# A change to a kernel

A Trainium2 kernel in raw Bass. Each change is traced through the code before it is run; then its result is given, and at the end why.

## The inputs

From the reference program:

~~~python
kernel_name = 'mk_metaformer_d2_conv_nchw512_r2_2c0a2f'
~~~

The reference program's inputs, by name, type and shape:

~~~text
x: float32 [4, 256, 32, 32]
L0_conv_norm_g: float32 [256]
L0_conv_norm_b: float32 [256]
L0_conv_in_proj_w: float32 [256, 64]
L0_conv_conv_w: float32 [128, 4]
L0_conv_conv_b: float32 [128]
L0_conv_x_proj_w: float32 [36, 128]
L0_conv_dt_proj_w: float32 [128, 4]
L0_conv_dt_proj_b: float32 [128]
L0_conv_A_log: float32 [128, 16]
L0_conv_D_param: float32 [128]
L0_conv_out_proj_w: float32 [64, 128]
L0_conv_proj_w: float32 [256, 256]
L0_conv_proj_b: float32 [256]
L0_conv_skip_scale: float32 [1]
L0_ffn_kernel: float32 [256, 256]
L0_ffn_bias: float32 [256]
L0_ffn_input_scale: float32 [1]
L0_ffn_kernel_scale: float32 [1]
L0_ffn_output_grad_scale: float32 [1]
L1_conv_gn_gamma: float32 [256]
L1_conv_gn_beta: float32 [256]
L1_conv_wq: float32 [256, 256]
L1_conv_bq: float32 [256]
L1_conv_wk: float32 [256, 256]
L1_conv_bk: float32 [256]
L1_conv_wv: float32 [256, 256]
L1_conv_bv: float32 [256]
L1_conv_wp: float32 [256, 256]
L1_conv_bp: float32 [256]
L1_ffn_gate_w: float32 [8, 256]
L1_ffn_w1: float32 [8, 1024, 256]
L1_ffn_b1: float32 [8, 1024]
L1_ffn_w2: float32 [8, 256, 1024]
L1_ffn_b2: float32 [8, 256]
~~~

## The kernel

This version passes the check below. Parts that the changes do not touch are left out, as marked.

~~~python
import math
from collections import namedtuple
from contextlib import ExitStack
import concourse.bass as bass
from concourse import mybir
F32 = mybir.dt.float32
BF16 = mybir.dt.bfloat16
U32 = mybir.dt.uint32
ALU = mybir.AluOpType
ACT = mybir.ActivationFunctionType
AX_X = mybir.AxisListType.X
P = 128
B, C, L = 4, 256, 1024
CT = C // P
NH = 2
HL = L // NH
NC = 4
DM = C // NC
DI = 128
NS = 16
# ... lines 21 to 27 left out
NB = L // P
E = 8
HID = 1024
# ... lines 31 to 39 left out
SERIES_TOP = ((LOG_CUBIC[0] * LOG_SERIES + LOG_CUBIC[1]) * LOG_SERIES + LOG_CUBIC[2]) * LOG_SERIES
LOG_SCALE = 1.0 / (1.0 + LOG_SERIES)
# ... lines 42 to 47 stand in the diff
TOK = B * L
# ... lines 49 to 55 stand in the diff
    return i % NS in TURNED_DRIVES[i // NS]
def turned_drives(i):
# ... lines 58 to 88 left out
ROUTING_CONSTANTS = (("iota_e", [P, NG_, E]), ("iota_p", [P, P]), ("iota_u", [P, UNITS]), ("token", [P, 2, NG_, 2]),
                     ("empty", [P, NT]), ("before", [P, P]))
# ... lines 91 to 97 stand in the diff
        def sem(name):
            return ctx.enter_context(nc.semaphore(name))
# ... lines 100 to 112 left out
        psum = ctx.enter_context(nc.psum_tensor("psum", [P, 8, 512], F32))
        ident = sb("ident", [P, P])
# ... lines 115 to 117 left out
        proj_w = sb("proj_w", [P, CT, C])
# ... lines 119 to 160 left out
        dt_w = shared(DI)
# ... lines 162 to 176 left out
        XC = shared(NC, L)
# ... lines 178 to 186 left out
        X = shared(NB, C)
# ... lines 188 to 230 left out
        decays = [psum[:, 2 * k:2 * k + 2, :].rearrange("p h n -> p (h n)") for k in range(2)]
        op = psum[:, 2:4, :]
# ... lines 233 to 239 stand in the diff
        fold_dve = sem("fold_dve"); fold_pe = sem("fold_pe")
# ... lines 241 to 243 left out
        xi_ready = sem("xi_ready"); xc_done = sem("xc_done"); z_ready = sem("z_ready"); sz_done = sem("sz_done")
        dtp_ready = sem("dtp_ready"); bcp_ready = sem("bcp_ready")
        sp_abs = sem("sp_abs"); sp_exp = sem("sp_exp"); sp_ln = sem("sp_ln"); sp_log = sem("sp_log"); sp_relu = sem("sp_relu"); sp_sq = sem("sp_sq"); sp_step = sem("sp_step")
# ... lines 247 to 258 left out
        val_done = sem("val_done"); q_step = sem("q_step"); qt_ready = sem("qt_ready"); qc_done = sem("qc_done")
# ... lines 260 to 265 left out
        qk_rows_ready = sem("qk_rows_ready"); qk_rows_done = sem("qk_rows_done")
# ... lines 267 to 273 stand in the diff
        first_loads = [
            (ident[:, :], t["c_ident"]), (cols[:, :], t["cols"]), (in_w[0:DM, :], t["in_wT"]), (in_w[DM:P, :], t["in_wT"]),
# ... lines 276 to 288 left out
        def _(sp):
# ... lines 290 to 293 left out
            def store_x3(b):
                sp.wait_ge(x3_done, (b + 1) * 4)
                sp.dma_start(out[0:TOK, :].rearrange("(b n p) c -> b p n c", n=NB, p=P)[b], X2[:, :, :]).then_inc(stored, 16)
            def store_tm(b):
                sp.wait_ge(tm_done, (b + 1) * NB)
                sp.dma_start(xm_rows.rearrange("(b n p) c -> b p n c", n=NB, p=P)[b], TM).then_inc(stored, 16)
            def store_bc(b):
                sp.wait_ge(brow_ready, b + 1)
                sp.dma_start(bc_rows[bass.ds(b, 1)].rearrange("o n l -> (o n) l"), BCF).then_inc(brow_stored, 16)
# ... lines 303 to 308 left out
            def load_b(b, i):
# ... lines 310 to 318 left out
                sp.dma_start(B_REP[k], row.broadcast_to((P, L))).then_inc(b_loaded[k], 16)
            def load_c(b, i):
# ... lines 321 to 326 left out
                sp.dma_start(c_rep(q), row.broadcast_to((P, L))).then_inc(c_loaded_rows[q % 2], 16)
# ... lines 328 to 332 left out
            for name, _ in ROUTING_CONSTANTS:
                sp.dma_start(routing[name][:], t["c_" + name]).then_inc(c_loaded, 16)
# ... lines 335 to 349 left out
            with sp.Fori(1, B) as b:
# ... lines 351 to 358 left out
                for i in range(4, NI + 2):
# ... lines 360 to 363 left out
                    if i == NEXT_AT:
                        sp.wait_ge(stored, b * 32)
# ... lines 366 to 376 left out
            sp.wait_ge(ym_done, B * NC)
# ... lines 378 to 381 left out
            sp.wait_ge(x1_done, B * NB)
            sp.dma_start(W2[:, E - 1, :, :], t["w2T"][E - 1]).then_inc(experts_loaded, 16)
# ... lines 384 to 390 stand in the diff
        def _(pe):
            def mm(o, lhsT, rhs, start, stop, **k):
                return nc.tensor.matmul(o, lhsT, rhs, start=start, stop=stop, **k)
            def turn(o, src):
                return nc.tensor.transpose(o, src, ident[:, :])
            def xhat_turn(b, c):
                pe.wait_ge(xhat_done, b * NB + NB)
                for n in range(NB):
# ... lines 399 to 405 stand in the diff
                for k in range(TAPS):
                    o = PAD - TAPS + 1 + k + h * HL
                    for u in range(2):
                        q = slice(DM * u, DM * u + DM)
                        i = mm(psum[:, 4 + 2 * u + h, :], conv_in_w[q, k, :], XN[q, j, o:o + HL], k == 0,
                               k == TAPS - 1)
                        if k == TAPS - 1:
                            i.then_inc(xi_ready, 1)
            def dt_linear(b, c):
                pe.wait_ge(xc_done, (b * NC + c // 2 * 2) * NH + (4 if c else 3))
# ... lines 416 to 423 stand in the diff
                               skip_group_check=True)
                i.then_inc(bcp_ready, 1)
            def bc_minus(b, q):
                pe.wait_ge(bc_part, b * 3 + q + 1)
                pe.wait_ge(brow_ready, b + 1)
                for h in range(NH):
                    i = mm(psum[:, 6 + h, :], minus_b[:, :], BC_PARTS[q][:, h * HL:(h + 1) * HL], False, q == 1,
                           skip_group_check=True)
                i.then_inc(bc_rest, 1)
            def bc_turn(b):
                pe.wait_ge(sp_relu, (b + 1) * NC)
                pe.wait_ge(brow_ready, b + 1)
                for n in range(NB):
                    i = turn(psum[:, 4 + n // 4, (n % 4) * P:(n % 4 + 1) * P], BCF[:, n * P:(n + 1) * P])
                i.then_inc(tok_turned, 1)
            def z_pair(b, j):
# ... lines 440 to 442 left out
                for h in range(NH):
                    if j:
                        pe.wait_ge(sz_done, b * NC * NH + 2 * h + 2)
# ... lines 446 to 493 left out
            def ffn(p, h):
                pe.wait_ge(qc_done, p * 2 + h + 1)
                for k in (2 * h, 2 * h + 1):
                    for n in (2 * k, 2 * k + 1):
                        at = psum[:, k, (n % 2) * C:(n % 2 + 1) * C]
# ... lines 499 to 521 left out
            def group_var(p):
                pe.wait_ge(g_step, p * 5 + 2)
                pe.wait_ge(gram_done, p * 3 + 3)
                mm(psum[:, 0, 0:2], group_w[:, :], g_sq, True, True).then_inc(g_var_ready, 1)
# ... lines 526 to 546 left out
            def attend(p):
# ... lines 548 to 559 left out
                mm(psum[:, 0, 0:C], ones_row, bp_row, False, True).then_inc(fb_ready, 1)
            def out_linear(p, ks):
                pe.wait_ge(f_done, p * 4 + 4)
                for k in ks:
                    bank = PO_BANKS[k]
# ... lines 565 to 570 left out
                    i.then_inc(po_ready, 1)
            def tm_turn(p, h):
                pe.wait_ge(x3_done, p * 4 + (2 + 2 * h))
# ... lines 574 to 577 left out
            def gate(p):
                for h in range(NH):
                    pe.wait_ge(xmt_done, p * 2 + h + 1)
# ... lines 581 to 585 left out
            def start(b):
# ... lines 587 to 615 stand in the diff
                ffn(p, 0)
                q_turn(p, 1)
                if go_on:
# ... lines 619 to 643 left out
                if go_on:
                    z_pair(b, 0)
                tm_turn(p, 0)
# ... lines 647 to 652 stand in the diff
                def read_done(i):
# ... lines 654 to 732 left out
            mm(psum[:, 3, 0:DI], xproj_dt[:, :], dtw[:, :], True, True).then_inc(prep_pe, 1)
# ... lines 734 to 740 left out
        def _(act):
# ... lines 742 to 769 left out
            def silu_x(b, j):
                for h in range(NH):
                    for u in range(2):
# ... lines 773 to 781 stand in the diff
            def bc_part_of(b, q):
                if q:
                    act.wait_ge(bc_rest, b * 2 + q)
                nc.scalar.activation(halves(BC_PARTS[q]), psum[:, 6:8, :], ACT.Copy).then_inc(bc_part, 1)
            def read_bc(b):
                act.wait_ge(bcp_ready, b + 1)
                nc.scalar.activation(halves(BCF), psum[:, 6:8, :], ACT.Copy).then_inc(brow_ready, 1)
                bc_part_of(b, 0)
            def bc_tokens(b):
                act.wait_ge(tok_turned, b * (NC + 1) + 1)
                at = psum[:, 4:6, :].rearrange("p g (n c k) -> p (g n) c k", n=4, c=NC)[:, :, :, 0:NS]
                nc.scalar.activation(B_TOK, at, ACT.Copy).then_inc(tok_copied, 1)
            def exp_of(b, c):
                n = b * NC + c
                e = DT[:, c, :]
                act.wait_ge(sp_abs, n + 1)
                nc.scalar.activation(e, e, ACT.Exp, scale=-1.0).then_inc(sp_exp, 1)
                act.wait_ge(sp_exp, n + 1)
                nc.scalar.activation(log_tile(c), e, ACT.Ln, scale=LOG_SCALE, bias=log_shift[:, :]).then_inc(sp_log, 1)
            def logs_of(b, c):
                n = b * NC + c
                if c >= 2:
                    act.wait_ge(sp_step, b * (NC * SP_STEPS) + ((c - 1) * SP_STEPS))
                nc.scalar.activation(square_tile(c), DT[:, c, :], ACT.Square, scale=SERIES_SCALE,
                                     bias=series_shift[:, :]).then_inc(sp_sq, 1)
                act.wait_ge(sp_log, n + 1)
                nc.scalar.activation(log_tile(c), log_tile(c), ACT.Relu).then_inc(sp_ln, 1)
            def silu_z(b, j):
# ... lines 810 to 813 left out
                for h in range(NH):
                    for u in range(2):
                        act.wait_ge(z_ready, (b * NC + 2 * j) * NH + 2 * h + u + 1)
# ... lines 817 to 830 left out
            def token_norm(k, p, h, dst, src, signal):
                act.wait_ge(rs_done[k], p * NRS[k] + (h + 1) * (NRS[k] // 2))
                for n in range(4 * h, 4 * h + 4):
                    nc.scalar.activation(dst[:, n, 0:C], src[:, n, :], ACT.Identity, scale=token_rs[:, k, n:n + 1],
                                         bias=token_nb[:, k, n:n + 1]).then_inc(signal, 1)
# ... lines 836 to 840 left out
            def q_copy(p, h):
                act.wait_ge(qt_ready, p * 2 + h + 1)
                nc.scalar.activation(QBC[:, :, h * HL:(h + 1) * HL], psum[:, 2 * h:2 * h + 2, :], ACT.Copy).then_inc(qc_done, 1)
# ... lines 844 to 873 left out
            def tm_copy(p, h):
                act.wait_ge(tm_turned, p * 2 + h + 1)
                nc.scalar.activation(XMT[:, :, h * HL:(h + 1) * HL], psum[:, TM_BANKS[h]:TM_BANKS[h] + 2, :],
                                     ACT.Copy).then_inc(xmt_done, 1)
            def start(b):
# ... lines 879 to 882 left out
                    first_square(b, n)
# ... lines 884 to 914 stand in the diff
                    affine(b, 0)
                    affine(b, 1)
                for h in range(NH):
                    token_sqrt(0, p, h, eps5[:, :])
                for h in range(NH):
                    token_sqrt(1, p, h, scal[:, 7:8])
                    token_norm(1, p, h, VAL, X1, val_done)
                if go_on:
                    silu_x(b, 0)
# ... lines 924 to 933 stand in the diff
                nc.scalar.preload_act_table_set(EXP_LN)
                if go_on:
                    exp_of(b, 0)
# ... lines 937 to 943 left out
                hc_copy(p, 1)
# ... lines 945 to 954 stand in the diff
                    for c in range(2, NC):
                        exp_of(b, c)
# ... lines 957 to 970 left out
            def scans(b, after):
                def decay(i):
                    c, s = i // NS, i % NS
                    if i == 0 and after:
                        act.wait_ge(xmt_done, b * 2)
# ... lines 976 to 991 left out
                def scale_blocks(i):
# ... lines 993 to 996 left out
                    done = sum(n for at, n in behind.items() if at < i)
# ... lines 998 to 1007 left out
                for i in range(NI):
# ... lines 1009 to 1023 left out
                        first_square(b + 1, n)
                    if k == 2 and n == 0:
# ... lines 1026 to 1031 stand in the diff
            scans(0, False)
            with act.Fori(1, B) as b:
# ... lines 1034 to 1037 left out
        def _(pool):
# ... lines 1039 to 1044 left out
            def steps_of_dt(b, c):
                pool.wait_ge(sp_relu, b * NC + c + 1)
                pool.wait_ge(sp_step, b * (NC * SP_STEPS) + (c * SP_STEPS + SP_STEPS))
                nc.gpsimd.tensor_tensor(DT[:, c, :], DTX[:, c, :], log_tile(c), ALU.add).then_inc(dt_done, 1)
                pool.wait_ge(xc_done, b * (NC * NH) + (c * NH + (NH if c % 2 else NH + 1)))
                pool.wait_ge(dt_done, b * NC + (c + 1))
                nc.gpsimd.tensor_tensor(DTX[:, c, :], DT[:, c, :], XC[:, c, :], ALU.mult).then_inc(dtx_done, 1)
# ... lines 1052 to 1113 left out
        def _(dve):
# ... lines 1115 to 1135 left out
            def log1p(b, c):
                n = b * NC + c
                t, log = square_tile(c), log_tile(c)
                dve.wait_ge(sp_sq, n + 1)
                v.scalar_tensor_tensor(t, t, SERIES_REST, DT[:, c, :], ALU.add, ALU.mult).then_inc(sp_step, 1)
                dve.wait_ge(sp_step, n * SP_STEPS + 1)
                dve.wait_ge(sp_ln, n + 1)
                v.scalar_tensor_tensor(log, t, SERIES_TOP, log, ALU.min, ALU.add).then_inc(sp_step, 1)
                dve.wait_ge(sp_step, n * SP_STEPS + 2)
# ... lines 1145 to 1152 left out
            def rstd(k, p, h):
                m = slice(4 * h, 4 * h + 4)
                done = p * NRS[k] + h * (NRS[k] // 2)
# ... lines 1156 to 1192 left out
            def quantize(p, h):
                m = slice(4 * h, 4 * h + 4)
                val, mag = VAL[:, m, :], MAG[:, m, :]
                done = [p * 10 + 5 * h, 0]
                def step(i):
                    done[1] += 1
                    i.then_inc(q_step, 1)
                    dve.wait_ge(q_step, done[0] + done[1])
# ... lines 1201 to 1277 left out
            def out_weight(p):
                for c in range(CT):
                    dve.wait_ge(f_ready, p * 2 + c + 1)
                    at, off = slice(c * P, c * P + P), slice((1 - c) * P, (1 - c) * P + P)
# ... lines 1282 to 1320 left out
            def route(p):
# ... lines 1322 to 1324 left out
            def between(p, b):
                go_on = b is not None
# ... lines 1327 to 1347 left out
            def scans(b):
# ... lines 1349 to 1374 left out
                def last_chunk():
                    c, p0 = NC - 1, DM * ((NC - 1) % 2)
                    for h in range(NH):
                        at = slice(h * HL, (h + 1) * HL)
# ... lines 1379 to 1385 left out
                    for h in range(NH):
                        at = slice(h * HL, (h + 1) * HL)
# ... lines 1388 to 1453 left out
            for c in range(CT):
                fold(v.tensor_copy(NBR[:, c, :], NBB[:, c:c + 1].broadcast_to((P, P))))
            assert folds[0] == FOLD_NBR
# ... lines 1457 to 1462 stand in the diff
            assert folds[0] == FOLD_WG
# ... lines 1464 to 1468 left out
            fold(v.tensor_tensor(proj_w[:, :, :], proj_w[:, :, :], psum[:, 2, 0:C].unsqueeze(1).broadcast_to((P, CT, C)),
                                 ALU.subtract))
# ... lines 1471 to 1477 stand in the diff
                between(b - 1, b)
                scans(b)
            between(B - 1, None)
PREP_EPS, PREP_DVE, PREP_ALL = 6, 11, 11 + 3 + 2 + 6 + 5 + 1
# ... lines 1482 to 1486 left out
PO_BANKS = (2, 3, 1, 0)
TM_BANKS = (2, 0)
NRS = (2, 4, 4)
def lay_out(inp):
# ... lines 1491 to 1542 left out
    a["c_iota_u"] = np.ascontiguousarray(np.broadcast_to(first, (P, UNITS)))
    blocks = P * np.arange(NG_, dtype=np.float32)[None, :] + TOK * np.arange(1, 3, dtype=np.float32)[:, None]
    a["c_token"] = np.ascontiguousarray(np.stack([np.broadcast_to(blocks, (P, 2, NG_)),
# ... lines 1546 to 1552 stand in the diff
        def sem(name):
            return ctx.enter_context(nc.semaphore(name))
        psum = ctx.enter_context(nc.psum_tensor("psum_moe", [P, 8, 512], F32))
        iota_e, iota_p, iota_u, token, empty, before = (routing[name] for name, _ in ROUTING_CONSTANTS)
        ident = sb("m_ident", [P, P])
        b1 = sb("b1", [P, E, HB])
        b2 = sb("b2", [P, E, C])
        ones = sb("ones", [P, P])
# ... lines 1561 to 1573 stand in the diff
        STARTS = sb("starts", [P, 2, E])
        TEC = sb("tec", [P, UNITS, 2 * E])
        TEF = sb("tef", [P, UNITS])
        TEI = sb("tei", [P, UNITS], U32)
        TE = sb("te", [P, UNITS], mybir.dt.int32)
        ROWF = sb("rowf", [P, NT])
        EMPTY = sb("empty_row", [P, NT])
        ROW, TAB, GIX, SCAT = (sb(n, [P, NT], U32) for n in ("row", "tab", "gix", "scat"))
# ... lines 1582 to 1593 stand in the diff
        route = sem("route"); route_exp = sem("route_exp"); rank_ready = sem("rank_ready")
        onehot_ready = sem("onehot_ready"); onehot_used = sem("onehot_used"); onehot_tile = sem("onehot_tile")
        tab_step = sem("tab_step"); tab_done = sem("tab_done")
        gates_turned = sem("gates_turned"); gates_copied = sem("gates_copied"); gates_stored = sem("gates_stored")
# ... lines 1598 to 1602 left out
        C_ALL = 16 * len(consts)
        def width(u):
            return 2 if not isinstance(u, int) or u < PAIRS else 1
        def first_tile(u):
            return 2 * u if not isinstance(u, int) or u < PAIRS else u + PAIRS
# ... lines 1608 to 1612 left out
        def _(sp):
            for d, s in consts:
                sp.dma_start(d, s).then_inc(c_loaded, 16)
            sp.wait_ge(gates_copied, 1)
            sp.dma_start(gate_rows.rearrange("(a p) o -> a (p o)", p=P), P21T[:, :]).then_inc(gates_stored, 16)
            sp.wait_ge(gates_stored, 16)
            sp.wait_ge(added, NT * 16)
        @block.gpsimd
        def _(pool):
            def gather(tile):
                k = slots(tile)
                if tile >= 4:
                    pool.wait_ge(t1_ready, (tile // 2 if tile < 2 * PAIRS else tile - PAIRS) - 1)
                pool.indirect_dma_start(XG[:, k, :], None, xm_rows,
                                        bass.IndirectOffsetOnAxis(ap=TAB[:, tile:tile + 1], axis=0)).then_inc(xg_ready[k], 16)
            def gather_gate(tile):
                pool.indirect_dma_start(PS[:, tile:tile + 1], None, gate_rows,
                                        bass.IndirectOffsetOnAxis(ap=GIX[:, tile:tile + 1], axis=0)).then_inc(
                                            gate_there[slots(tile)], 16)
            def scatter_add(tile):
                pool.wait_ge(y_done, tile + 1)
                if tile:
# ... lines 1635 to 1648 stand in the diff
                    if j < width(u):
                        scatter_add(first_tile(u) + j)
                    if u + 4 < UNITS and j < width(u + 4):
                        gather(first_tile(u + 4) + j)
                        gather_gate(first_tile(u + 4) + j)
        @block.tensor
# ... lines 1655 to 1676 stand in the diff
                if not isinstance(u, int) or u >= 2:
                    pe.wait_ge(xgt_done, u - 1)
                for j in range(width(u)):
# ... lines 1680 to 1683 left out
            def up(u, k):
                w = width(u) * P
                pe.wait_ge(w1_copied, u + 1)
                pe.wait_ge(xgt_done, u + 1)
                for h in range(NH):
                    if not isinstance(u, int) or u:
                        pe.wait_ge(gelu_done, u * 2 + (h - 1))
                    for q in range(4):
                        for c in range(CT):
                            m = mm(psum[:, 2 * h + q // 2, (q % 2) * 2 * P:(q % 2) * 2 * P + w],
                                   W1S[:, k, c, (4 * h + q) * P:(4 * h + q + 1) * P], XGT[:, k, c, 0:w],
                                   c == 0, c == CT - 1)
                    m.then_inc(m1_ready, 1)
            def down(u, k):
                e = pe.value_load(TE[0:1, bass.ds(u, 1)], min_val=0, max_val=E - 1)
                if not isinstance(u, int) or u:
                    pe.wait_ge(y_biased, first_tile(u))
                pe.wait_ge(gelu_done, u * 2 + 2)
                for j in range(width(u)):
                    for q in range(HB):
# ... lines 1704 to 1714 stand in the diff
                down(u - 1, (k + 1) % 2)
# ... lines 1716 to 1725 left out
            down(UNITS - 1, (UNITS - 1) % 2)
        @block.scalar
# ... lines 1728 to 1733 stand in the diff
                w = width(u) * P
                e = act.value_load(TE[0:1, bass.ds(u, 1)], min_val=0, max_val=E - 1)
                if not isinstance(u, int) or u >= 2:
                    act.wait_ge(m2_ready, first_tile(u - 1) if isinstance(u, int) else u * 2 - 2)
# ... lines 1738 to 1752 left out
        def _(dve):
            v = nc.vector
            done = [0]
            def step(i):
                done[0] += 1
                i.then_inc(route, 1)
                dve.wait_ge(route, done[0])
# ... lines 1760 to 1773 left out
            step(v.scalar_tensor_tensor(LG2[:, :, :], OH1[:, :, :], -3.0e38, logits[:, :, :], ALU.mult, ALU.add))
            best(LG2[:, :, :], M2[:, :], OH2[:, :, :])
            step(v.tensor_tensor(DIF[:, :], M2[:, :], M1[:, :], ALU.subtract))
# ... lines 1777 to 1782 stand in the diff
            def flat(x):
# ... lines 1784 to 1808 left out
            for j, oh in enumerate((OH1, OH2)):
                step(v.tensor_tensor(EQ[:, :, :], oh[:, :, :], POS[:, :, :], ALU.mult))
                step(v.tensor_reduce(SLF[:, :], EQ[:, :, :], AX_X, ALU.add))
                step(v.tensor_copy(SLOT[:, j, :], SLF[:, :]))
            step(v.tensor_scalar(LO_I[:, :, :], SLOT[:, :, :], P - 1, None, ALU.bitwise_and))
# ... lines 1814 to 1847 stand in the diff
                table[0] += 1
# ... lines 1849 to 1852 left out
            v.tensor_scalar(TAB[:, :], ROW[:, :], TOK - 1, None, ALU.bitwise_and).then_inc(tab_done, 1)
            dve.wait_ge(tab_done, 1)
            v.tensor_scalar(GIX[:, :], ROW[:, :], 2 * TOK - 1, None, ALU.bitwise_and)
            table_step(v.tensor_copy(ROWF[:, :], ROW[:, :]))
# ... lines 1857 to 1862 stand in the diff
                v.tensor_copy(XGT[:, k, :, 0:w], psum[:, 6 + k, :].rearrange("p (c m) -> p c m", c=CT)[:, :, 0:w]).then_inc(xgt_done, 1)
            def copy_weights(u, k):
                e = dve.value_load(TE[0:1, bass.ds(u, 1)], min_val=0, max_val=E - 1)
                if not isinstance(u, int) or u >= 2:
                    dve.wait_ge(m1_ready, u * 2 - 2)
                v.tensor_copy(W1S[:, k, :, :].unsqueeze(1), W1[:, bass.ds(e, 1), :, :]).then_inc(w1_copied, 1)
            def result(u, j, there, free):
# ... lines 1870 to 1877 left out
                dve.wait_ge(gate_there[there[1]], there[2])
# ... lines 1879 to 1885 stand in the diff
            rows_turned(2, 0)
# ... lines 1887 to 1906 left out
def kernel(**inputs):
# ... lines 1908 to 1914 left out
    xm_rows = nc.dram_tensor("xm_rows", (B * L, C), F32).ap()
    gate_rows = nc.dram_tensor("gate_rows", (2 * TOK, 1), F32).ap()
    bc_rows = nc.dram_tensor("bc_rows", (B, P, L), F32).ap()
    with ExitStack() as ctx:
# ... lines 1919 to 1926 stand in the diff
~~~

## The check

Each version is built for the chip and then run in the instruction-level simulator with its race detector on. The run must end, and the outputs must be finite and agree with the reference within bounds. A version can fail by a data race, a semaphore race, a deadlock, NaN or inf, wrong values, a read of memory that it has not written, or a refusal by the build. The simulator fills memory that was never written with NaN and refuses most reads of bytes that still belong to an earlier tile. The race detector takes semaphore waits and drains, with what follows from them, as order. Queue order serves between TensorE's matmuls and transposes, except in the row-tile case below; on another engine it does not order a compute instruction's write after an earlier compute instruction's read, whatever the distance. It also counts as data races, when nothing orders them, two engines on one PSUM bank and 32-partition quadrant, reads included; two matmuls from different row tiles of one tiling mode into one bank and quadrant; and two Pool instructions in which different Q7 cores both read or both write the same 16 partitions, the cores being counted from each operand's start partition. A wait on an engine's compute instruction covers its earlier compute instructions. Most reads of SBUF or PSUM bytes last written under another tensor's name are refused, padding included.

## Change 1, to the kernel above

~~~diff
--- before.py
+++ after.py
@@ -42,6 +42,8 @@
 SP_STEPS = 2
 EXP_LN = "natural_log_exp_and_others"
 SQRT = "sqrt_and_others"
+SILU = "silu_and_others"
+GELU = "gelu_and_others"
 ROUND_AT = 1.5 * 2.0 ** 20
 NG_ = B * NB
 NT = 2 * B * L // P + E - 1
@@ -49,7 +51,7 @@
 PAIRS = 32
 UNITS = PAIRS + NT - 2 * PAIRS
 OUT_ROWS = TOK + 2 * P
-R_DIF, R_CHOSEN, R_ALL = 14, 15, 56
+R_DIF, R_CHOSEN, R_PLACES, R_ALL = 14, 15, 51, 58
 def on_pool(i):
     return i % NS in POOL_READS[i // NS]
 def is_turned(i):
@@ -91,7 +93,7 @@
 def expert_weights(experts):
     return (experts[:, 0:E * CT * HID].rearrange("p (e c h) -> p e c h", e=E, c=CT),
             experts[:, E * CT * HID:EXPERT_FLOATS].rearrange("p (e k c) -> p e k c", e=E, k=HB))
-def build_front(nc, t, out, xm_rows, bc_rows, logits, routing, experts):
+def build_front(nc, t, out, xm_rows, bc_rows, logits, routing, experts, stored):
     with ExitStack() as ctx:
         def sb(name, shape, dt=F32):
             return ctx.enter_context(nc.sbuf_tensor(f"{name}_sb", shape, dt))
@@ -233,7 +235,7 @@
         crep = psum[:, 4:6, :]
         ysum = psum[:, 6:8, :]
         TURNED = (4, 6)
-        DT_BANK = (4, 6, 6, 4)
+        DT_BANK, FIRST_DT_BANK = (4, 6, 6, 4), (4, 6, 4, 4)
         S_BANKS = (2, 3)
         w_first = sem("w_first"); w_rest = sem("w_rest"); c_loaded = sem("c_loaded"); experts_loaded = sem("experts_loaded")
         prep_dve = sem("prep_dve"); prep_act = sem("prep_act"); prep_pe = sem("prep_pe")
@@ -267,7 +269,7 @@
         sc_ready = sem("sc_ready"); sm_step = sem("sm_step"); sm_exp = sem("sm_exp"); sm_rec = sem("sm_rec")
         att_done = sem("att_done"); pa_ready = sem("pa_ready"); pa_done = sem("pa_done")
         f_ready = sem("f_ready"); f_done = sem("f_done"); fb_ready = sem("fb_ready"); fb_sum = sem("fb_sum"); fb_done = sem("fb_done")
-        po_ready = sem("po_ready"); x3_done = sem("x3_done"); stored = sem("stored")
+        po_ready = sem("po_ready"); x3_done = sem("x3_done")
         tm_done = sem("tm_done"); log_done = sem("log_done"); tm_turned = sem("tm_turned"); xmt_done = sem("xmt_done")
         gate_ready = sem("gate_ready"); gate_done = sem("gate_done")
         block = ctx.enter_context(nc.Block())
@@ -384,7 +386,6 @@
             store_x3(B - 1)
             store_tm(B - 1)
             sp.wait_ge(experts_loaded, 2 * E * 16)
-            sp.wait_ge(stored, B * 32)
             sp.wait_ge(next_loaded, (B + 1) * 16)
             sp.wait_ge(c_loaded, 16 * len(ROUTING_CONSTANTS))
         @block.tensor
@@ -399,7 +400,9 @@
                     i = turn(psum[:, TURNED[c] + n // 4, (n % 4) * P:(n % 4 + 1) * P], X2[:, n, c * P:(c + 1) * P])
                 i.then_inc(xh_turned, 1)
             def conv_pair(b, j, h):
-                if j:
+                if j and isinstance(b, int):
+                    pe.wait_ge(xc_done, b * NC * NH + 2 * h + 2)
+                elif j:
                     pe.wait_ge(sp_relu, b * NC + 2)
                 else:
                     pe.wait_ge(x_aff, b * CT + CT)
@@ -416,8 +419,17 @@
                 for h in range(NH):
                     i = mm(psum[:, DT_BANK[c] + h, :], dt_w[:, :], XC[:, c, h * HL:(h + 1) * HL], True, True)
                 i.then_inc(dtp_ready, 1)
+            def first_dt_linear(b, c):
+                if c < 2:
+                    pe.wait_ge(xc_done, (b * NC + 2) * NH + (3 + c))
+                else:
+                    pe.wait_ge(sp_relu, b * NC + (1 if c == 2 else 3))
+                bank = FIRST_DT_BANK[c]
+                for h in range(NH):
+                    i = mm(psum[:, bank + h, :], dt_w[:, :], XC[:, c, h * HL:(h + 1) * HL], True, True)
+                i.then_inc(dtp_ready, 1)
             def bc_linear(b):
-                pe.wait_ge(sp_relu, b * NC + 3)
+                pe.wait_ge(sp_relu, b * NC + (2 if isinstance(b, int) else 3))
                 for h in range(NH):
                     for c in range(NC):
                         i = mm(psum[32 * c:32 * c + 32, 6 + h, :], bc_w[:, :], XC[:, c, h * HL:(h + 1) * HL], True, False,
@@ -587,29 +599,35 @@
                 xhat_turn(b, 0)
                 xhat_turn(b, 1)
                 pe.wait_ge(prep_dve, PREP_DVE)
-                conv_pair(b, 0, 0)
-                conv_pair(b, 0, 1)
-                dt_linear(b, 0)
-                dt_linear(b, 1)
+                for j in range(2):
+                    conv_pair(b, j, 0)
+                    conv_pair(b, j, 1)
+                first_dt_linear(b, 0)
+                first_dt_linear(b, 1)
+                first_dt_linear(b, 2)
+                bc_linear(b)
+                first_dt_linear(b, 3)
+                bc_minus(b, 0)
+                bc_turn(b)
                 fold_weights()
-                conv_pair(b, 1, 0)
-                conv_pair(b, 1, 1)
+                bc_minus(b, 1)
                 fold_mean()
-                dt_linear(b, 2)
-                dt_linear(b, 3)
-                bc_linear(b)
-                bc_turn(b)
-                bc_minus(b, 0)
-                bc_minus(b, 1)
                 z_pair(b, 0)
                 z_pair(b, 1)
                 pe.wait_ge(fold_dve, FOLD_DVE)
+            def keep_warm(signal, counts, columns):
+                for k in counts:
+                    pe.wait_ge(signal, k)
+                    mm(psum[:, 7, 0:columns], ident[:, :], proj_w[:, 0, 0:columns], True, True)
             def between(p, b):
                 go_on = b is not None
                 proj(p)
                 if go_on:
                     conv_pair(b, 0, 0)
                     conv_pair(b, 0, 1)
+                if not go_on:
+                    keep_warm(val_done, [p * NB + n + 1 for n in range(4)], P)
+                    keep_warm(q_step, [p * 10 + n + 1 for n in range(4)], C)
                 q_turn(p, 0)
                 if go_on:
                     dt_linear(b, 0)
@@ -647,6 +665,8 @@
                 tm_turn(p, 1)
                 if go_on:
                     z_pair(b, 1)
+                else:
+                    keep_warm(xmt_done, [p * 2 + 1] * 4, P)
                 gate(p)
             def scans(b):
                 pe.wait_ge(sz_done, (b + 1) * NC * NH)
@@ -773,9 +793,9 @@
                         act.wait_ge(xi_ready, (b * NC + 2 * j) * NH + 2 * h + u + 1)
                         nc.scalar.activation(XC[:, 2 * j + u, h * HL:(h + 1) * HL], psum[:, 4 + 2 * u + h, :], ACT.Silu,
                                              bias=dcols[:, 0:1]).then_inc(xc_done, 1)
-            def read_dt(b, c):
+            def read_dt(b, c, banks):
                 n = b * NC + c
-                at = psum[:, DT_BANK[c]:DT_BANK[c] + 2, :]
+                at = psum[:, banks[c]:banks[c] + 2, :]
                 act.wait_ge(dtp_ready, n + 1)
                 nc.scalar.activation(halves(DT[:, c, :]), at, ACT.Abs, bias=dcols[:, 1:2]).then_inc(sp_abs, 1)
                 nc.scalar.activation(halves(DTX[:, c, :]), at, ACT.Relu, bias=dcols[:, 1:2]).then_inc(sp_relu, 1)
@@ -884,31 +904,31 @@
                 first_std(b)
                 for n in range(NB):
                     first_norm(b, n)
+                nc.scalar.preload_act_table_set(SILU)
                 act.wait_ge(w_first, W_FIRST)
                 affine(b, 0)
                 affine(b, 1)
+                silu_x(b, 0)
+                silu_x(b, 1)
+                for c in range(NC - 1):
+                    read_dt(b, c, FIRST_DT_BANK)
+                read_bc(b)
+                read_dt(b, NC - 1, FIRST_DT_BANK)
+                nc.scalar.preload_act_table_set(EXP_LN)
                 act.wait_ge(w_rest, W_REST)
                 nc.scalar.activation(a_neg[:, :], alog[:, :], ACT.Exp).then_inc(prep_act, 1)
-                silu_x(b, 0)
-                read_dt(b, 0)
-                read_dt(b, 1)
-                nc.scalar.preload_act_table_set(EXP_LN)
-                for c in range(2):
+                for c in range(NC):
                     exp_of(b, c)
+                    if c == 0:
+                        act.wait_ge(prep_dve, PREP_ALL)
+                        bc_tokens(b)
+                    if c < 2:
+                        bc_part_of(b, c + 1)
                     logs_of(b, c)
-                silu_x(b, 1)
-                read_dt(b, 2)
-                read_dt(b, 3)
-                read_bc(b)
-                nc.scalar.preload_act_table_set(EXP_LN)
-                for c in range(2, NC):
-                    exp_of(b, c)
-                    logs_of(b, c)
-                    if c == 2:
-                        bc_tokens(b)
-                    bc_part_of(b, c - 1)
+                nc.scalar.preload_act_table_set(SILU)
                 silu_z(b, 0)
                 silu_z(b, 1)
+                nc.scalar.preload_act_table_set(EXP_LN)
             def between(p, b):
                 go_on = b is not None
                 if go_on:
@@ -924,10 +944,10 @@
                 q_copy(p, 0)
                 nc.scalar.preload_act_table_set(SQRT)
                 if go_on:
-                    read_dt(b, 0)
+                    read_dt(b, 0, DT_BANK)
                 q_copy(p, 1)
                 if go_on:
-                    read_dt(b, 1)
+                    read_dt(b, 1, DT_BANK)
                 for h in range(NH):
                     token_sqrt(2, p, h, eps6[:, :])
                     token_norm(2, p, h, XT, X2, h_done)
@@ -945,10 +965,10 @@
                 scores(p)
                 if go_on:
                     logs_of(b, 1)
-                    read_dt(b, 2)
+                    read_dt(b, 2, DT_BANK)
                 softmax(p)
                 if go_on:
-                    read_dt(b, 3)
+                    read_dt(b, 3, DT_BANK)
                 attend(p)
                 if go_on:
                     read_bc(b)
@@ -1026,6 +1046,7 @@
                         first_std(b + 1)
                     if k == 3:
                         first_norm(b + 1, n)
+            nc.scalar.preload_act_table_set(SQRT)
             act.wait_ge(prep_dve, PREP_EPS)
             start(0)
             act.wait_ge(prep_dve, PREP_ALL)
@@ -1457,6 +1478,7 @@
             dve.wait_ge(prep_act, 1)
             prep(v.tensor_scalar(a_neg[:, :], a_neg[:, :], -1.0, None, ALU.mult))
             assert steps[0] == PREP_ALL
+            log1p(0, 0)
             dve.wait_ge(fold_pe, 1)
             fold(v.tensor_tensor(CB[:, :], psum[:, 2, 0:C], CB[:, :], ALU.add))
             fold(v.tensor_tensor(proj_w[:, :, :], proj_w[:, :, :], NG.unsqueeze(2).broadcast_to((P, CT, C)), ALU.mult))
@@ -1471,7 +1493,7 @@
             fold(v.tensor_tensor(gate_w[:, :, :], gate_w[:, :, :], psum[:, 2, C:C + E].unsqueeze(1).broadcast_to((P, CT, E)),
                                  ALU.subtract))
             assert folds[0] == FOLD_DVE
-            for c in range(NC):
+            for c in range(1, NC):
                 log1p(0, c)
             scans(0)
             with dve.Fori(1, B) as b:
@@ -1546,7 +1568,7 @@
                                                   np.broadcast_to(r[:, None, None], (P, 2, NG_))], axis=3))
     a["c_before"] = (r[:, None] < r[None, :]).astype(np.float32)
     return a
-def build_moe(nc, t, xm_rows, gate_rows, logits, routing, experts, out):
+def build_moe(nc, t, xm_rows, gate_rows, logits, routing, experts, out, stored):
     with ExitStack() as ctx:
         def sb(name, shape, dt=F32):
             return ctx.enter_context(nc.sbuf_tensor(f"{name}_sb", shape, dt))
@@ -1561,13 +1583,16 @@
         restart = sb("restart", [P, E, NG_])
         W1, W2 = expert_weights(experts)
         EQ, CAND, OH1, OH2, LG2, POS = (sb(n, [P, NG_, E]) for n in ("eq", "cand", "oh1", "oh2", "lg2", "pos"))
+        W1S = sb("w1s", [P, 2, CT, HID])
+        XG = sb("XG", [P, 4, C])
         TOT, INCL = (sb(n, [P, E, NG_]) for n in ("tot", "incl"))
         M1, M2, IDX, DIF, EX, SLF = (sb(n, [P, NG_]) for n in ("m1", "m2", "idx", "dif", "ex", "slf"))
         P21 = sb("p21", [P, 2, NG_])
         P21T = sb("p21t", [2 * NG_, P])
         SLOT = sb("slot", [P, 2, NG_], U32)
         LO_I, HI_I = (sb(n, [P, 2, NG_], U32) for n in ("lo_i", "hi_i"))
-        LO, HI = (sb(n, [P, 2, NG_]) for n in ("lo", "hi"))
+        LO, HI = (sb(n, [P, 2, NG_], BF16) for n in ("lo", "hi"))
+        TOKB = sb("tokb", [P, 2, 2, NG_], BF16)
         PADI, PAIRI = (sb(n, [P, E], U32) for n in ("padi", "pairi"))
         PADF, PAIRF, ODDF, PINC, OINC, OSTART, SHIFT, DELTA = (
             sb(n, [P, E]) for n in ("padf", "pairf", "oddf", "pinc", "oinc", "ostart", "shift", "delta"))
@@ -1582,12 +1607,11 @@
         PS = sb("ps", [P, NT])
         HGT = sb("hgt", [P, 2, HB, 2 * P])
         onehots = HGT[:, 0, :, :].rearrange("p k m -> p (k m)").bitcast(BF16)
-        OLO = onehots[:, 0:16 * P].rearrange("p (g k m) -> p g k m", g=2, k=8)
-        TILE1 = onehots[:, 16 * P:16 * (P + NT)].rearrange("p (g k t) -> p g k t", g=2, k=8)
-        OHI = HGT[:, 1, :, :].rearrange("p k m -> p (k m)").bitcast(BF16)[:, 0:32 * NT].rearrange(
-            "p (g k i t) -> p g k i t", g=2, k=8, i=2)
-        W1S = sb("w1s", [P, 2, CT, HID])
-        XG = sb("XG", [P, 4, C])
+        OLO = onehots[:, 0:16 * P].rearrange("p (g m k) -> p g m k", g=2, k=8)
+        TILE1 = onehots[:, 16 * P:16 * (P + NT)].rearrange("p (g t k) -> p g t k", g=2, k=8)
+        upper = HGT[:, 1, :, :].rearrange("p k m -> p (k m)").bitcast(BF16)
+        OHI = upper[:, 0:32 * NT].rearrange("p (g n k) -> p g n k", g=2, k=8)
+        IOTA8 = upper[:, 32 * NT:32 * NT + 8 * P].rearrange("p (m k) -> p m k", k=8)
         XGT = sb("XGT", [P, 2, CT, 2 * P])
         YS = sb("YS", [P, 4, C])
         c_loaded = sem("c_loaded")
@@ -1635,14 +1659,15 @@
                     pool.wait_ge(added, tile * 16)
                 pool.indirect_dma_start(out, bass.IndirectOffsetOnAxis(ap=SCAT[:, tile:tile + 1], axis=0),
                                         YS[:, tile % 4, :], None, compute_op=ALU.add).then_inc(added, 16)
+            pool.wait_ge(stored, B * 32)
             pool.wait_ge(tab_done, 1)
-            for tile in range(4):
+            for tile in range(6):
                 gather(tile)
             pool.wait_ge(tab_done, 2)
             pool.wait_ge(gates_stored, 16)
             for tile in range(8):
                 gather_gate(tile)
-                if tile >= 4:
+                if tile >= 6:
                     gather(tile)
             for u in range(UNITS):
                 for j in range(2):
@@ -1655,22 +1680,28 @@
         def _(pe):
             def mm(o, lhsT, rhs, start, stop, **k):
                 return nc.tensor.matmul(o, lhsT, rhs, start=start, stop=stop, **k)
+            def keep_warm(signal, counts, columns):
+                for k in counts:
+                    pe.wait_ge(signal, k)
+                    mm(psum[:, 7, 0:columns], before[:, :], before[:, 0:columns], True, True)
+            keep_warm(route, range(2, R_CHOSEN), P)
             pe.wait_ge(route, R_CHOSEN)
             flat = LG2[:, :, :].rearrange("p n e -> p (n e)")
             mm(psum[:, 0, 0:NG_ * E], before[:, :], flat, True, True)
             mm(psum[:, 1, 0:NG_ * E], ones[:, :], flat, True, True).then_inc(rank_ready, 1)
+            keep_warm(route, range(R_CHOSEN + 2, R_PLACES, 2), P)
             for g in range(8):
                 pe.wait_ge(onehot_ready, 2 * g + 2)
                 for k in range(8):
-                    i = mm(psum[:, 2, 0:2 * NT], OLO[:, g % 2, k, :],
-                           OHI[:, g % 2, k, :, :].rearrange("p i t -> p (i t)"), g == 0 and k == 0,
+                    i = mm(psum[:, 2, 0:2 * NT], OLO[:, g % 2, :, k], OHI[:, g % 2, :, k], g == 0 and k == 0,
                            g == 7 and k == 7)
                 i.then_inc(onehot_used, 1)
-                if g == 0:
-                    pe.wait_ge(route, R_ALL)
-                    pe.wait_ge(c_loaded, C_ALL)
-                    nc.tensor.transpose(psum[0:2 * NG_, 3, 0:P], P21[:, :, :].rearrange("p j n -> p (j n)"),
-                                        ident[:, :]).then_inc(gates_turned, 1)
+            keep_warm(tab_done, (1, 2), P)
+            keep_warm(route, range(R_PLACES + 1, R_ALL), P)
+            pe.wait_ge(route, R_ALL)
+            pe.wait_ge(c_loaded, C_ALL)
+            nc.tensor.transpose(psum[0:2 * NG_, 3, 0:P], P21[:, :, :].rearrange("p j n -> p (j n)"),
+                                ident[:, :]).then_inc(gates_turned, 1)
             def turn_rows(u, k, ready):
                 for j in range(width(u)):
                     pe.wait_ge(xg_ready[2 * k + j], ready)
@@ -1704,11 +1735,9 @@
                         m = mm(psum[:, 4 + j, 0:C], HGT[:, k, q, j * P:(j + 1) * P], W2[:, bass.ds(e, 1), q, :],
                                q == 0, q == HB - 1)
                     m.then_inc(m2_ready, 1)
-            pe.wait_ge(route, R_ALL)
-            pe.wait_ge(c_loaded, C_ALL)
             turn_rows(0, 0, 16)
+            up(0, 0)
             turn_rows(1, 1, 16)
-            up(0, 0)
             def step(u, k, ready):
                 turn_rows(u + 1, (k + 1) % 2, ready)
                 up(u, k)
@@ -1728,6 +1757,7 @@
         def _(act):
             act.wait_ge(route, R_DIF)
             nc.scalar.activation(EX[:, :], DIF[:, :], ACT.Exp).then_inc(route_exp, 1)
+            nc.scalar.preload_act_table_set(GELU)
             act.wait_ge(route, R_ALL)
             act.wait_ge(c_loaded, C_ALL)
             def gelu(u, k):
@@ -1777,6 +1807,8 @@
             assert done[0] == R_DIF
             step(v.tensor_tensor(LG2[:, :, :], OH1[:, :, :], OH2[:, :, :], ALU.add))
             assert done[0] == R_CHOSEN
+            step(v.tensor_copy(IOTA8[:, :, :], iota_p[:, :].unsqueeze(2).broadcast_to((P, P, 8))))
+            step(v.tensor_copy(TOKB[:, :, :, :].rearrange("p i j n -> p j n i"), token[:, :, :, :]))
             dve.wait_ge(rank_ready, 1)
             step(v.tensor_copy(TOT[:, :, :].rearrange("p e n -> p n e"),
                                psum[:, 1, 0:NG_ * E].rearrange("p (n e) -> p n e", n=NG_)))
@@ -1814,34 +1846,22 @@
             step(v.tensor_scalar(HI_I[:, :, :], SLOT[:, :, :], 7, None, ALU.logical_shift_right))
             step(v.tensor_copy(LO[:, :, :], LO_I[:, :, :]))
             step(v.tensor_copy(HI[:, :, :], HI_I[:, :, :]))
-            dve.wait_ge(route_exp, 1)
-            step(v.tensor_scalar(P21[:, 0, :], EX[:, :], 1.0, None, ALU.add))
-            step(v.reciprocal(P21[:, 1, :], P21[:, 0, :]))
-            step(v.tensor_tensor(P21[:, 0, :], EX[:, :], P21[:, 1, :], ALU.mult))
-            early = done[0]
-            assert early == R_ALL - 4
+            assert done[0] == R_PLACES
             lo, hi = (x[:, :, :].rearrange("p j n -> p (j n)") for x in (LO, HI))
-            tok = token[:, :, :, :].rearrange("p j n i -> p (j n) i")
+            tok = TOKB[:, :, :, :].rearrange("p i j n -> p i (j n)")
             for g in range(8):
                 s = slice(8 * g, 8 * g + 8)
                 if g >= 2:
                     dve.wait_ge(onehot_used, g - 1)
-                v.tensor_tensor(OLO[:, g % 2, :, :], iota_p[:, :].unsqueeze(1).broadcast_to((P, 8, P)),
-                                lo[:, s].unsqueeze(2).broadcast_to((P, 8, P)), ALU.is_equal).then_inc(onehot_ready, 1)
-                v.tensor_tensor(TILE1[:, g % 2, :, :], iota_p[:, 0:NT].unsqueeze(1).broadcast_to((P, 8, NT)),
-                                hi[:, s].unsqueeze(2).broadcast_to((P, 8, NT)), ALU.is_equal).then_inc(onehot_tile, 1)
+                v.tensor_tensor(TILE1[:, g % 2, :, :], IOTA8[:, 0:NT, :], hi[:, s].unsqueeze(1).broadcast_to((P, NT, 8)),
+                                ALU.is_equal).then_inc(onehot_tile, 1)
+                v.tensor_tensor(OLO[:, g % 2, :, :], IOTA8[:, :, :], lo[:, s].unsqueeze(1).broadcast_to((P, P, 8)),
+                                ALU.is_equal).then_inc(onehot_ready, 1)
                 dve.wait_ge(onehot_tile, g + 1)
-                v.tensor_tensor(OHI[:, g % 2, :, :, :], TILE1[:, g % 2, :, :].unsqueeze(2).broadcast_to((P, 8, 2, NT)),
-                                tok[:, s, :].unsqueeze(3).broadcast_to((P, 8, 2, NT)), ALU.mult).then_inc(onehot_ready, 1)
-                if g == 0:
-                    step(v.tensor_tensor(TEC[:, :, :], STARTS[:, :, :].rearrange("p a e -> p (a e)").unsqueeze(1).broadcast_to(
-                        (P, UNITS, 2 * E)), iota_u[:, :].unsqueeze(2).broadcast_to((P, UNITS, 2 * E)), ALU.is_le))
-                    step(v.tensor_reduce(TEF[:, :], TEC[:, :, :], AX_X, ALU.add))
-                    step(v.tensor_scalar(TEI[:, :], TEF[:, :], -1.0, None, ALU.add))
-                    step(v.tensor_scalar(TE[:, :].bitcast(U32), TEI[:, :], E - 1, None, ALU.bitwise_and))
-                    assert done[0] == R_ALL
-            dve.wait_ge(gates_turned, 1)
-            v.tensor_copy(P21T[:, :], psum[0:2 * NG_, 3, 0:P]).then_inc(gates_copied, 1)
+                for i in range(2):
+                    m = v.tensor_tensor(OHI[:, g % 2, i * NT:(i + 1) * NT, :], TILE1[:, g % 2, :, :],
+                                        tok[:, i, s].unsqueeze(1).broadcast_to((P, NT, 8)), ALU.mult)
+                m.then_inc(onehot_ready, 1)
             dve.wait_ge(onehot_used, 8)
             table = [0]
             def table_step(i):
@@ -1857,6 +1877,16 @@
             table_step(v.scalar_tensor_tensor(EMPTY[:, :], ROWF[:, :], 1.0, empty[:, :], ALU.is_lt, ALU.mult))
             table_step(v.tensor_copy(ROWF[:, :], TAB[:, :]))
             v.tensor_tensor(SCAT[:, :], ROWF[:, :], EMPTY[:, :], ALU.add).then_inc(tab_done, 1)
+            step(v.tensor_tensor(TEC[:, :, :], STARTS[:, :, :].rearrange("p a e -> p (a e)").unsqueeze(1).broadcast_to(
+                (P, UNITS, 2 * E)), iota_u[:, :].unsqueeze(2).broadcast_to((P, UNITS, 2 * E)), ALU.is_le))
+            step(v.tensor_reduce(TEF[:, :], TEC[:, :, :], AX_X, ALU.add))
+            step(v.tensor_scalar(TEI[:, :], TEF[:, :], -1.0, None, ALU.add))
+            step(v.tensor_scalar(TE[:, :].bitcast(U32), TEI[:, :], E - 1, None, ALU.bitwise_and))
+            dve.wait_ge(route_exp, 1)
+            step(v.tensor_scalar(P21[:, 0, :], EX[:, :], 1.0, None, ALU.add))
+            step(v.reciprocal(P21[:, 1, :], P21[:, 0, :]))
+            step(v.tensor_tensor(P21[:, 0, :], EX[:, :], P21[:, 1, :], ALU.mult))
+            assert done[0] == R_ALL
             def rows_turned(u, k):
                 w = width(u) * P
                 dve.wait_ge(t1_ready, u + 1)
@@ -1879,7 +1909,10 @@
                 dve.wait_ge(y_biased, tile + 1)
                 v.tensor_scalar(ys, ys, PS[:, bass.ds(tile, 1)], None, ALU.mult).then_inc(y_done, 1)
             dve.wait_ge(c_loaded, C_ALL)
+            dve.wait_ge(stored, B * 32)
             copy_weights(0, 0)
+            dve.wait_ge(gates_turned, 1)
+            v.tensor_copy(P21T[:, :], psum[0:2 * NG_, 3, 0:P]).then_inc(gates_copied, 1)
             rows_turned(0, 0)
             copy_weights(1, 1)
             rows_turned(1, 1)
@@ -1919,8 +1952,9 @@
         logits = ctx.enter_context(nc.sbuf_tensor("logits_sb", [P, NG_, E], F32))
         routing = {name: ctx.enter_context(nc.sbuf_tensor(name + "_sb", shape, F32)) for name, shape in ROUTING_CONSTANTS}
         experts = ctx.enter_context(nc.sbuf_tensor("experts_sb", [P, EXPERT_FLOATS], F32))
-        build_front(nc, t, out, xm_rows, bc_rows, logits, routing, experts)
-        build_moe(nc, t, xm_rows, gate_rows, logits, routing, experts, out)
+        stored = ctx.enter_context(nc.semaphore("stored"))
+        build_front(nc, t, out, xm_rows, bc_rows, logits, routing, experts, stored)
+        build_moe(nc, t, xm_rows, gate_rows, logits, routing, experts, out, stored)
     r = run_bass_kernel_spmd(nc, [arrays], core_ids=[0])
     got = r.results[0]["out"]
     return np.ascontiguousarray(got[0:TOK].reshape(B, L, C).transpose(0, 2, 1)).reshape(B, C, 32, 32)
~~~

### Trace

1. Hunks in order.
 - Constants: `SILU`, `GELU`, `R_PLACES` 51, `R_ALL` 56 to 58, `FIRST_DT_BANK`.
 - `stored` moves to the outer context, and SP's final wait for 128 leaves the front.
 - Front PE: new waits in `conv_pair`, `first_dt_linear`, an earlier `bc_linear`, a reordered `start`, `keep_warm` into bank 7.
 - Front ACT: bank argument, reordered `start`, table preloads.
 - DVE: `log1p(0, 0)` ahead of the folds that follow `fold_pe` 1.
 - MoE memory: `W1S` and `XG` allocated earlier; `LO`, `HI`, `TOKB` in bf16; one-hot layouts with k innermost; `IOTA8` in `HGT[:, 1]`.
 - Pool: `stored` wait, six early gathers.
 - MoE PE: warm matmuls, later transpose, `up(0, 0)` before `turn_rows(1, 1, 16)`.
 - ACT preload; DVE reorder of table, TE and P21.

2. Convolution banks. Is a bank overwritten before silu reads it? Pair j writes `psum[:, 4 + 2 * u + h, :]`. For b=0, j=1 the wait is `2 * h + 2`: 2, then 4. `silu_x(0, 0)` counts h0u0=1, h0u1=2, h1u0=3, h1u1=4. Count 2 frees banks 4 and 6; count 4 frees 5 and 7.

3. dt banks. Pair 1 counts 5 to 8. c=0 waits 4+3=7, the last read of banks 4,5 (h1u0). c=1 waits 8, the last read of 6,7. c=2 reuses 4,5 at `sp_relu` 1, whose Relu follows the Abs; a wait on a compute instruction covers earlier compute instructions of that engine. `bc_linear` takes 6,7 at `sp_relu` 2. c=3 takes 4,5 at `sp_relu` 3. ACT reads with `(4, 6, 4, 4)`, then `DT_BANK` in the loop, where PE still runs `dt_linear`. `dtp_ready` goes 1,2,3,4 around `bcp_ready` 1, matching `read_dt` 0,1,2, `read_bc`, `read_dt` 3.

4. BC banks. `bc_minus(0, 0)` waits `bc_part` 1 and `brow_ready` 1, so both copies of 6,7 are finished. `bc_turn` waits `sp_relu` 4, which frees 4,5. `bc_part_of(b, 1)` waits `bc_rest` 1 and `bc_part_of(b, 2)` waits 2. `bc_minus(b, 1)` waits `bc_part` 2, issued in ACT's c=0 pass.

5. Does the reordered start form a cycle?
 - ACT's `prep_dve` wait for PREP_ALL needs DVE past `prep_act` 1, and the `a_neg` Exp stands before it.
 - `bc_tokens` needs `bc_turn`, whose inputs are already issued by ACT.
 - `log1p(0, 0)` needs `sp_sq` 1 and `sp_ln` 1 from `logs_of(0, 0)`, after PREP_ALL and before any wait on folds.
 - DVE then takes `fold_pe` 1 from `fold_weights`.
 - ACT c=1 needs `bc_rest` 2, from PE after `fold_weights`. ACT c=2 needs `sp_step` 2, already given; c=3 needs 4, from `log1p(0, 1)` after the folds. `fold_mean` follows `bc_minus(b, 1)`, which needs only ACT's c=0 pass. No printed cycle.

6. Inputs moved earlier: `minus_b`, `bc_w` and `dcols` are now used before ACT's W_REST wait, and BCF and BC_PARTS may be written before PREP_ALL. Their writers and arena places are left out; printed lines show the PREP_DVE, W_FIRST and, for B_TOK and the second and third BC_PARTS, PREP_ALL waits. This remains a risk without a finding.

7. Front `keep_warm`. Does bank 7 meet a reader? It runs only in `between(3, None)`. When `go_on` holds, convolution and z products occupy 4 to 7 at the same places, and printed between-work uses 0 to 3 (`ffn` bank k, `PO_BANKS`, `TM_BANKS`). `proj`'s lines are omitted, but the go-on convolution writes bank 7 right behind it. Wait values 25 to 28 on `val_done`, 31 to 34 on `q_step` and 7 on `xmt_done` lie within the counts for p=3. SBUF operands are legal for TensorE, with at most 256 fp32 columns.

8. Step counts in MoE. Old R_ALL 56 less four TE steps is 52, less three P21 steps is 49 after the `HI` copy. Two new steps give 51, R_PLACES. Then 4+3 gives 58, R_ALL. PE's warm ranges 2..14, 17..49 and 52..57 are all reached without PE input beyond `rank_ready` and `onehot_used`, both issued first.

9. One-hot space and values. NT is 71. OLO takes 2048 and TILE1 1136 bf16 elements, 3184 of 4096. OHI takes 2272 and IOTA8 1024, 3296 of 4096. No overlap. LO reaches 127 and HI 70. Token parts are multiples of 128 up to 8192+31·128=12160=95·128, or rows up to 127. All are exact in bf16. OHI columns are `i * NT` plus t, the old `(i t)` order; `tok[:, i, s]` keeps the `(j n)` order used by `lo` and `hi`.

10. One-hot ordering. At g=0 OLO gives count 1; the second OHI half gives 2 and covers the first. PE waits 2. At g=2 DVE waits `onehot_used` 1; PE reached that behind `onehot_ready` 2, so DVE's own g=0 reads of TILE1 are ordered too. g=7 waits 6 and PE waits 16. IOTA8 and TOKB sit behind `step` waits. The strided lhsT and rhs select k in one partition row of each operand; dim 0 stays the partition.

11. Reuse of HGT by gelu: ACT waits `route` 58, which covers all DVE one-hot work, and gelu consumes `up`, which PE issues after the one-hot matmuls. Bank 3: the P21T copy reads it, and `up(0, 0)` writes it. DVE issues that copy before `rows_turned(0, 0)`, and `up` waits `xgt_done` 1, so it is covered. Warm bank 7 meets `turn_rows(1)` only in TensorE order.

12. Pool. Tiles 4 and 5 wait `t1_ready` 1 before any gate gather. PE's `turn_rows(0, 0, 16)` needs tiles 0 and 1 plus `route` 58, not the gates. Tiles 6 and 7 wait 2. `turn_rows(1)` now follows `up(0, 0)`, which needs `w1_copied` 1 and `xgt_done` 1. DVE supplies the first before and the second after its wait for `gates_turned`, which PE issued earlier. SP stores the gates from `gates_copied` 1 without Pool. No cycle. A refill of slot 0 cannot satisfy PE's first wait, since it follows `t1_ready` 1.

13. `stored`. Final stores read X2 and TM while MoE begins. Gathers from `xm_rows`, XG and the scatters follow Pool's wait for 128, and W1S follows DVE's. Constants and routing tiles are written before that. Whether any of them lies over X2 or TM depends on omitted front allocations; no overlap is printed. A DMA semaphore certifies landing only at its full count, as the Trainium skill's DMA page says; 128 is the full count of eight stores.

14. Tables. In `start` Exp and Silu, and in the MoE part Gelu, each follow a preload of a named set; the Trainium skill's ScalarE page puts cheap fillers (relu, copy, identity, abs) in every set, covering affine, Abs, Relu and Copy.

15. Weighing. Every printed ordering closes. The riskiest new accesses are MoE writes beside the last stores, closed for W1S and XG by `dve.wait_ge(stored, B * 32)` and `pool.wait_ge(stored, B * 32)`. A race through hidden addresses or late weights is the main alternative. The forecast is a pass.

Verdict before the run: it passes the check (chance of passing: 76 in 100).

### Result

The version failed with a semaphore race.

~~~text
SemaphoreRace: DVE (I-10998) waits for semaphore $241 gate_there0 >= 16, which can be met by Pool (I-7659) (incremented it to 16) and also by Pool (I-7671) (incremented it to 32): on hardware the wait may pass after either.
~~~

## Trying a fix

DVE's wait for 16 on `gate_there0` should count only tile 0's gate gather, but tile 4's, likely in the same slot, raises the count to 32 with no wait between. Both gathers also stood so before. Then `gather(4)` followed `gather_gate(4)`, and its arrival likely covered both gates before `turn_rows(2)`, `down(0)` and DVE's wait. The line `for tile in range(6):` issues gathers 4 and 5 ahead of every gate, so that cover is gone; slot 1 has the same gap. This repair orders each second gate after the first one's landing, while gathers 4 and 5 stay early. Tile 8's gate gets the same behind tile 4's: neither `y_done` 1 nor `t1_ready` 3 proves that landing any more. Pool can supply both.

~~~diff
--- before.py
+++ after.py
@@ -1667,7 +1667,11 @@
             pool.wait_ge(gates_stored, 16)
             for tile in range(8):
+                if tile >= 4:
+                    pool.wait_ge(gate_there[slots(tile)], 16)
                 gather_gate(tile)
                 if tile >= 6:
                     gather(tile)
+            for tile in range(4):
+                pool.wait_ge(gate_there[slots(tile)], 32)
             for u in range(UNITS):
                 for j in range(2):
~~~

Each second gate gather is issued after the 16 increments that DVE's first wait counts, and the third round after all 32. The waits rest only on gathers already issued, so they add no cycle. The values assume four slots, each taken twice by tiles 0 to 7, which fits the message and `XG`. Later gates stay behind the `added` waits as before. A fault hidden in the front or in late loads is the remaining risk; a pass is likelier. Chance of passing: 80 in 100.

The patched version passed the check.

The pass bears out that the added waits close the reported race with `range(6)` kept. The waits for 32 guard the third round, which the message did not name. The patched version was not run on a chip. The patch cures the fault and gives up overlap: the first four gates must land before their slot's next, and all eight before `scatter_add(0)`. No run tested the two waits apart. That tiles 0 to 7 fill four slots twice was guessed from left-out `slots`, and the calls that give DVE's waits their slot and count in `there` are left out too. Later rounds, still resting on `added`, got no gate wait.

## Why change 1 failed

What decides is when an increment that a wait for at least a count did not count is safe: when it is ordered after the wait, or after the increments that the wait counted, or when other waits already show the waiting engine that the counted ones have landed. The patch uses the second way. The Trainium skill's DMA page gives the harm otherwise: two DMAs in flight on one semaphore can fill the count together, before the first has landed. `PS` could then be stale, so a chip could be harmed too (not run). Before the change, Pool's order of gate ahead of rows was likely the protection, through the rows' arrival; no run shows it.

The trace in hindsight. Step 12 missed the fault by what it left out. It took up the gate gathers only for deadlock ("No cycle") and checked sharing only for `xg_ready`: "A refill of slot 0 cannot satisfy PE's first wait". It never paired `.then_inc(gate_there[slots(tile)], 16)` with `dve.wait_ge(gate_there[there[1]], there[2])`. `gather` has a `t1_ready` wait for `tile >= 4`; `gather_gate` has none. Eight gates over the four slots of `XG` would have pointed to a shared count. Step 12 noted that tiles 4 and 5 now wait for `t1_ready` 1 "before any gate gather", but not that this removes the old order of gate 4 before `gather(4)`.

Step 15's "Every printed ordering closes" is therefore false. Step 13 used the full-count rule for `stored` but did not apply the same page's warning about DMAs sharing a semaphore to the gates. The hidden addresses and late weights named as risks were not the reported failure; the patched version keeps those lines.

To carry over. When a change moves DMAs or the waits between them, take each wait for at least a count, for data and gates separately. Check that an increment which it does not count is ordered after that wait, or after the increments that it counted, unless other waits already show the waiting engine that the counted ones have landed.
